# A change to a kernel

A Trainium2 kernel in raw Bass. Each change is traced through the code before it is run; then its result is given, and at the end why.

## The inputs

From the reference program:

~~~python
kernel_name = 'mk_decoder_postln_d1_seqx_r4_5b04f4'
~~~

The reference program's inputs, by name, type and shape:

~~~text
x: float32 [4, 512, 512]
ctx_1024: float32 [4, 64, 256]
L0_attn_w_qkv: float32 [1536, 512]
L0_attn_w_swiglu: float32 [4096, 512]
L0_attn_w_out: float32 [512, 2048]
L0_xattn_Wq: float32 [512, 512]
L0_xattn_bq: float32 [512]
L0_xattn_Wk: float32 [256, 512]
L0_xattn_bk: float32 [512]
L0_xattn_Wv: float32 [256, 512]
L0_xattn_bv: float32 [512]
L0_xattn_Wkv_dca: float32 [256, 1024]
L0_xattn_bkv_dca: float32 [1024]
L0_xattn_qn_w: float32 [32]
L0_xattn_qn_b: float32 [32]
L0_xattn_kn_w: float32 [32]
L0_xattn_kn_b: float32 [32]
L0_xattn_kn_dca_w: float32 [32]
L0_xattn_kn_dca_b: float32 [32]
L0_xattn_Wo: float32 [512, 512]
L0_xattn_bo: float32 [512]
L0_ffn_weight: float32 [512, 512]
L0_ffn_scale: float32 [512]
L0_ffn_expert_masks: float32 [32, 512, 512]
L0_ffn_router_w: float32 [32, 512]
~~~

## The kernel

This version passes the check below. Parts that the changes do not touch are left out, as marked.

~~~python
import numpy as np
import concourse.bass as bass
from concourse import mybir
from contextlib import ExitStack
fp32 = mybir.dt.float32
fp32r = mybir.dt.float32r
bf16 = mybir.dt.bfloat16
i32 = mybir.dt.int32
u32 = mybir.dt.uint32
ALU = mybir.AluOpType
ACT = mybir.ActivationFunctionType
AX = mybir.AxisListType
P = 128
NBATCH = 4
S = 512
T = NBATCH * S
D = 512
DC = D // P
EPS_RMS = 1.1920929e-07
EPS_CUM = 1e-6
def this(i, n, m):
# ... lines 22 to 55 stand in the diff
        xsq_made = sem("a_xsq_made")
        xsq_add = sem("a_xsq_add")
        x_ms = sem("a_x_ms")
# ... lines 59 to 76 stand in the diff
                return wh[:, n], wl[:, n]
            return xyh[:, :, n * S:(n + 1) * S], xyl[:, :, n * S:(n + 1) * S]
        def half(buf, par, c):
            return buf[:, par * DC + c, :]
        def tokens(buf, b, c):
# ... lines 82 to 108 stand in the diff
                    for j in range(N_PROJ):
                        which, c = j // DC, j % DC
# ... lines 111 to 119 stand in the diff
                            xh, xl = tokens(xyh, b, kc), tokens(xyl, b, kc)
                            nc.tensor.matmul(out, wh[:, w, kc, cols], xl, start=kc == 0, stop=False)
                            nc.tensor.matmul(out, wh[:, w, kc, cols], xh, start=False, stop=False)
                            mm = nc.tensor.matmul(out, wl[:, w, kc, cols], xh, start=False, stop=kc == DC - 1)
                        mm.then_inc(proj, 1)
                        if j == DC + 2 or j == 2 * DC + 2:
                            w = j // DC - 1
                            pe.wait_ge(sq_add, this(b, N_ADD, 3 * w + 3))
                            pe.wait_ge(c_scaled, last(b, N_C, 3 * w + 1))
                            mean_square(bank[6 + w], sqsum[:, w]).then_inc(ms_made, 1)
        @block.scalar
        def _(act):
            def root(dst, src, sem, value):
                nc.scalar.activation(dst, src, ACT.Ln, bias=eps[:, 0:1]).then_inc(sem, 1)
# ... lines 134 to 176 stand in the diff
                pool.wait_ge(xsq_made, n + 1)
                if n >= 2:
                    pool.wait_ge(x_ms, n - 1)
                nc.gpsimd.tensor_tensor(sq[:, 0:2], sq[:, 0:2], sq[:, 2:4], ALU.add).then_inc(xsq_add, 1)
                pool.wait_ge(xsq_add, 2 * n + 1)
                nc.gpsimd.tensor_tensor(sqsum[:, n % 2], sq[:, 0], sq[:, 1], ALU.add).then_inc(xsq_add, 1)
            pool.wait_ge(x_ms, NBATCH)
            with pool.Fori(0, NBATCH // 2) as pair:
                for par in range(2):
                    b = pair * 2 + par
                    for w, buf in enumerate((kbuf, qbuf)):
                        for c in range(1, DC):
                            pool.wait_ge(kq_read, this(b, N_KQ, DC * w + c + 1))
                            if c == 1:
                                pool.wait_ge(ms_made, last(b, 2, w + 1))
                            else:
                                pool.wait_ge(sq_add, this(b, N_ADD, 3 * w + c - 1))
                            nc.gpsimd.tensor_tensor(sqsum[:, w], sq[:, DC * w] if c == 1 else sqsum[:, w],
                                                    sq[:, DC * w + c], ALU.add).then_inc(sq_add, 1)
                    for w, buf in enumerate((kbuf, qbuf)):
                        pool.wait_ge(c_scaled, this(b, N_C, 3 * w + 3))
# ... lines 198 to 247 stand in the diff
    FC = FE // P
    STEPS = 2 * NBATCH
    N_UV, N_OUT = FC * STEPS, 4 * STEPS
    with ExitStack() as held:
        def sb(name, shape, dtype):
            return held.enter_context(nc.sbuf_tensor(name, shape, dtype))
        def sem(name):
# ... lines 255 to 276 stand in the diff
        def passes(eng, body):
            with eng.Fori(0, NE // 2 - 1) as i:
                body(i, False)
            body(NE // 2 - 1, True)
# ... lines 281 to 303 stand in the diff
                w, b = s // NBATCH, s % NBATCH
                for c in range(FC):
                    pe.wait_ge(h_done, of(i, N_UV, FC, s - 1, c + 1))
                    for g in range(2):
                        out = bank[2 * c + g][:, :]
                        cols = slice(c * P, (c + 1) * P)
                        for kc in range(DC):
                            y_hi, y_lo = yh[:, kc, b * S:(b + 1) * S], yl[:, kc, b * S:(b + 1) * S]
                            nc.tensor.matmul(out, sh[w][:, kc, g, cols], y_lo, start=kc == 0, stop=False)
                            nc.tensor.matmul(out, sh[w][:, kc, g, cols], y_hi, start=False, stop=False)
                            mm = nc.tensor.matmul(out, sl[w][:, kc, g, cols], y_hi, start=False, stop=kc == DC - 1)
                    mm.then_inc(uv_done, 1)
            def down(i, s):
                w = s // NBATCH
                pe.wait_ge(h_lo, of(i, N_UV, FC, s, FC))
                for n in range(4):
                    pe.wait_ge(added, of(i, N_OUT, 4, s - 1, n + 1))
                    out = bank[4 + n][:, :]
                    rows = slice(n * P, (n + 1) * P)
# ... lines 323 to 328 left out
            def body(i, final):
                for s in range(STEPS):
                    if s % NBATCH == 0:
                        pe.wait_ge(w_lo, 4 * i + 2 * (s // NBATCH) + 2)
                    up(i, s)
                    if s >= 1:
                        down(i, s - 1)
                down(i, STEPS - 1)
            passes(pe, body)
        def fetched(i, s, final):
            return s % NBATCH == 1 and not (final and s // NBATCH == 1)
        @block.scalar
# ... lines 341 to 350 stand in the diff
                        act.wait_ge(uv_done, of(i, N_UV, FC, s, c + 1))
                        act.wait_ge(h_done, of(i, N_UV, FC, s - 1, c + 1))
                        nc.scalar.activation(silu[:, c], bank[2 * c + 1][:, :], ACT.Silu).then_inc(silu_done, 1)
                    act.wait_ge(out_done, of(i, N_OUT, 4, s - 2, 4))
                    for c in range(FC):
                        act.wait_ge(h_done, of(i, N_UV, FC, s, c + 1))
                        nc.scalar.activation(hh[s % 2][:, c], hf[s % 2][:, c], ACT.Copy).then_inc(h_hi, 1)
                    if fetched(i, s, final):
                        w = s // NBATCH
                        act.wait_ge(out_done, of(i, N_OUT, 4, 4 * w - 1, 4))
                        split_hi(2 * i + w + 1, 1 - w)
            passes(act, body)
        @block.vector
# ... lines 364 to 383 stand in the diff
                        dve.wait_ge(silu_done, of(i, N_UV, FC, s, c + 1))
                        nc.vector.tensor_tensor(hf[s % 2][:, c], bank[2 * c][:, :], silu[:, c], ALU.mult).then_inc(h_done, 1)
                    for c in range(FC):
                        dve.wait_ge(h_hi, of(i, N_UV, FC, s, c + 1))
                        nc.vector.tensor_tensor(hl[s % 2][:, c], hf[s % 2][:, c], hh[s % 2][:, c].bitcast(fp32),
                                                ALU.subtract).then_inc(h_lo, 1)
                    if fetched(i, s, final):
                        split_lo(2 * i + s // NBATCH + 1, 1 - s // NBATCH)
                    if s >= 1:
                        add(i, s - 1)
                add(i, STEPS - 1)
            passes(dve, body)
H, HD = 16, 32
HC = P // HD
KM, KD = 48, 16
KT = KM + KD
# ... lines 400 to 403 left out
def stage_context(nc, ins, kT, vrows, head_mean, biases, wqh, wql, woh, wol, bank):
    with ExitStack() as held:
        def sb(name, shape, dtype):
            return held.enter_context(nc.sbuf_tensor(name, shape, dtype))
        def sem(name):
            return held.enter_context(nc.semaphore(name))
# ... lines 410 to 422 left out
        eps = sb("c_eps", [P, 1], fp32)
        w_in, b_in, q_in, o_in = sem("c_w_in"), sem("c_b_in"), sem("c_q_in"), sem("c_o_in")
        consts, zeroed, placed = sem("c_consts"), sem("c_zeroed"), sem("c_placed")
# ... lines 426 to 431 left out
        block = held.enter_context(nc.Block())
        SPANS = [(0, KM), (KM, KT)]
        @block.sync
        def _(sp):
            for n, name in enumerate(("wk_main", "wk_last")):
                sp.dma_start(wk[:, n], ins[name].rearrange("(c p) n -> p c n", p=P)).then_inc(w_in, 16)
            sp.dma_start(ctx[:, :, :, :], ins["ctxT"].rearrange("(c p) b k -> p c b k", p=P)).then_inc(w_in, 16)
            for n, name in enumerate(("wv_main", "wv_last")):
                sp.dma_start(wv[:, n], ins[name].rearrange("(c p) n -> p c n", p=P)).then_inc(w_in, 16)
            sp.dma_start(wq[:, :, :], ins["wq"].rearrange("(c p) n -> p c n", p=P)).then_inc(q_in, 16)
            sp.dma_start(wo[:, :, :], ins["wo"].rearrange("(c p) n -> p c n", p=P)).then_inc(o_in, 16)
        @block.gpsimd
        def _(pool):
# ... lines 445 to 449 left out
            for h in range(HC):
                rows = slice(h * HD, (h + 1) * HD)
# ... lines 452 to 462 left out
        def _(act):
# ... lines 464 to 469 left out
            for c in range(DC):
                act.wait_ge(k_var, c + 1)
                nc.scalar.activation(rstd[:, c], bank[4 + c % 2][:, 0:NBATCH * KT], ACT.Ln,
                                     bias=eps[:, 0:1]).then_inc(k_root, 1)
# ... lines 474 to 483 left out
        def _(dve):
# ... lines 485 to 500 left out
            for c in range(DC):
                src = bank[c % 2][:, 0:NBATCH * KT].rearrange("p (b k) -> p b k", k=KT)
# ... lines 503 to 512 left out
            src = kc[:, :, :].rearrange("p c (b k) -> p (c b) k", k=KT)
# ... lines 514 to 526 left out
        def _(pe):
# ... lines 528 to 560 left out
def stage_cross(nc, ins, acc, logits, kT, vrows, head_mean, biases, identity, wqh, wql, woh, wol, bank):
    PAIRS = H // 2
    NT = S // P
    NE = 32
# ... lines 565 to 567 left out
    with ExitStack() as held:
        def sb(name, shape, dtype=fp32):
            return held.enter_context(nc.sbuf_tensor(name, shape, dtype))
        def sem(name):
            return held.enter_context(nc.semaphore("x_" + name))
# ... lines 573 to 588 left out
        eps = sb("x_eps", [P, 2])
        io_in, consts, zeroed = sem("in"), sem("consts"), sem("zeroed")
# ... lines 591 to 596 left out
        block = held.enter_context(nc.Block())
        def at(b, name, m):
            return this(b, names[name], m)
        def before(b, name):
# ... lines 601 to 611 left out
        def _(sp):
            sp.dma_start(bo[:, :], ins["bo"].broadcast_to([P, D])).then_inc(io_in, 16)
            sp.dma_start(router[:, :, :], ins["routerT"].rearrange("(c p) e -> p c e", p=P)).then_inc(io_in, 16)
# ... lines 615 to 859 left out
NE = 32
NT = T // P
NSLOT = NT + NE - 1
def stage_route(nc, acc, logits, pos, top, tile_expert, sorted_x, bank):
    with ExitStack() as held:
        def sb(name, shape, dtype=fp32):
            return held.enter_context(nc.sbuf_tensor("r_" + name, shape, dtype))
        def sem(name):
            return held.enter_context(nc.semaphore("r_" + name))
# ... lines 869 to 874 left out
        ones = sb("ones", [P, P], bf16)
# ... lines 876 to 880 left out
        tiles, end, base = sb("tiles", [P, NE]), sb("end", [P, NE]), sb("base", [P, NE])
# ... lines 882 to 884 left out
        consts, steps_done, exps, counted, placed = (sem("consts"), sem("steps"), sem("exps"), sem("counted"),
                                                     sem("placed"))
        ready, scattered = sem("ready"), sem("scattered")
        block = held.enter_context(nc.Block())
# ... lines 889 to 909 left out
        def _(act):
            act.wait_ge(exps, 1)
            nc.scalar.activation(ex[:, :, :], ex[:, :, :], ACT.Exp).then_inc(exps, 1)
        @block.tensor
        def _(pe):
            pe.wait_ge(consts, N_CONST)
            pe.wait_ge(placed, 1)
            flat = onehot_b[:, :, :].rearrange("p n e -> p (n e)")
            nc.tensor.matmul(bank[0][:, :], below[:, :], flat, start=True, stop=True).then_inc(counted, 1)
            nc.tensor.matmul(bank[1][:, :], ones[:, :], flat, start=True, stop=True).then_inc(counted, 1)
        @block.vector
        def _(dve):
# ... lines 922 to 944 left out
            src, dst = total, run_a
            k = 1
            while k < NT:
# ... lines 948 to 950 left out
                src, dst = dst, (run_b if dst is run_a else run_a)
# ... lines 952 to 969 left out
def stage_experts(nc, ins, tile_expert, identity, sorted_x, sorted_y, bank):
    maskT, w_ffnT = ins["maskT"], ins["w_ffnT"]
    RING = 4
    with ExitStack() as held:
        def sb(name, shape, dtype=fp32):
            return held.enter_context(nc.sbuf_tensor("e_" + name, shape, dtype))
        def sem(name):
            return held.enter_context(nc.semaphore("e_" + name))
# ... lines 978 to 983 left out
        m_in, x_in, y_out = ([sem(f"{k}{i}") for i in range(RING)] for k in ("m_in", "x_in", "y_out"))
        counted = ("masked", "turned", "x_copied", "y", "y_copied")
        s = {k: sem(k) for k in counted}
        block = held.enter_context(nc.Block())
# ... lines 988 to 999 left out
        def rows(dram, t):
            return dram[bass.ds(t * P, P), :] if type(t) is not int else dram[t * P:(t + 1) * P, :]
        @block.sync
        def _(sp):
            sp.dma_start(m[RING - 1][:, :, :], w_ffnT.rearrange("(c p) n -> p c n", p=P)).then_inc(t_in, 16)
            def body(t, r):
                e = sp.value_load(tile_expert[0:1, bass.ds(t, 1)], min_val=0, max_val=NE - 1)
                sp.wait_ge(s["turned"], freed(t))
                sp.dma_start(xs[r][:, :], rows(sorted_x, t)).then_inc(x_in[r], 16)
                sp.wait_ge(s["y"], freed(t))
                if r == RING - 1:
                    sp.wait_ge(t_steps, 2)
                sp.dma_start(m[r][:, :, :], maskT[bass.ds(e, 1)].rearrange("o (c p) n -> p (o c) n", p=P)
                             ).then_inc(m_in[r], 16)
            passes(sp, body)
        @block.gpsimd
        def _(pool):
            for k in counted:
                pool.sem_inc(s[k], RING)
            for o in y_out:
                pool.sem_inc(o, 16)
        @block.vector
        def _(dve):
            dve.wait_ge(t_in, 16)
            nc.vector.tensor_scalar(low[:, :, :], m[RING - 1][:, :, :], -0.25, None, ALU.is_lt).then_inc(t_steps, 1)
            nc.vector.tensor_scalar(ternary[:, :, :], m[RING - 1][:, :, :], 0.25, None, ALU.is_gt).then_inc(t_steps, 1)
            dve.wait_ge(t_steps, 2)
            nc.vector.tensor_tensor(ternary[:, :, :], ternary[:, :, :], low[:, :, :], ALU.subtract).then_inc(t_steps, 1)
            dve.wait_ge(t_steps, 3)
            def body(t, r):
                dve.wait_ge(m_in[r], arrived(t, r))
                nc.vector.tensor_tensor(m[r][:, :, :], m[r][:, :, :], ternary[:, :, :], ALU.mult).then_inc(s["masked"], 1)
            passes(dve, body)
        @block.scalar
        def _(act):
# ... lines 1035 to 1053 left out
        def _(pe):
# ... lines 1055 to 1073 left out
def stage_last(nc, ins, out, acc, pos, top, sorted_y):
    RING = 4
    with ExitStack() as held:
        def sb(name, shape, dtype=fp32):
            return held.enter_context(nc.sbuf_tensor("l_" + name, shape, dtype))
        def sem(name):
            return held.enter_context(nc.semaphore("l_" + name))
        y = [sb(f"y{i}", [P, D]) for i in range(RING)]
        scale = sb("scale", [P, D])
        stats, moments, rstd, eps = (sb("stats", [P, NT, 6]), sb("moments", [P, NT, 2]), sb("rstd", [P, NT]),
                                     sb("eps", [P, 1]))
        scale_in, eps_set = sem("scale_in"), sem("eps_set")
        y_in = [sem(f"y_in{i}") for i in range(RING)]
        scaled, summed, stat, moment, root, normed, out_done = (
            sem(k) for k in ("scaled", "summed", "stat", "moment", "root", "normed", "out_done"))
        block = held.enter_context(nc.Block())
        @block.gpsimd
        def _(pool):
            nc.gpsimd.memset(eps[:, :], EPS_LN).then_inc(eps_set, 1)
            def gather(n):
                if n >= RING:
                    pool.wait_ge(summed, n - RING + 1)
                nc.gpsimd.indirect_dma_start(
                    out=y[n % RING][:, :], out_offset=None, in_=sorted_y,
                    in_offset=bass.IndirectOffsetOnAxis(ap=pos[:, n:n + 1], axis=0)).then_inc(y_in[n % RING], 16)
            for n in range(RING - 1):
                gather(n)
            pool.wait_ge(scale_in, 16)
            for n in range(NT):
                if n + RING - 1 < NT:
                    gather(n + RING - 1)
                pool.wait_ge(y_in[n % RING], 16 * (n // RING + 1))
                nc.gpsimd.tensor_tensor(y[n % RING][:, :], y[n % RING][:, :], scale[:, :], ALU.mult).then_inc(scaled, 1)
        @block.vector
        def _(dve):
            def finish(n):
                dve.wait_ge(root, 2 * n + 2)
                nc.vector.tensor_scalar(acc[:, n], acc[:, n], moments[:, n, 0:1], rstd[:, n:n + 1],
                                        ALU.subtract, ALU.mult).then_inc(normed, 1)
            for n in range(NT):
                dve.wait_ge(scaled, n + 1)
                nc.vector.scalar_tensor_tensor(acc[:, n], y[n % RING][:, :], top[:, n:n + 1], acc[:, n],
                                               ALU.mult, ALU.add).then_inc(summed, 1)
                dve.wait_ge(summed, n + 1)
                nc.vector.bn_stats(stats[:, n], acc[:, n]).then_inc(stat, 1)
                dve.wait_ge(stat, n + 1)
                nc.vector.bn_aggr(moments[:, n], stats[:, n]).then_inc(moment, 1)
                if n >= 1:
                    finish(n - 1)
            finish(NT - 1)
        @block.scalar
        def _(act):
            act.wait_ge(eps_set, 1)
            for n in range(NT):
                act.wait_ge(moment, n + 1)
                nc.scalar.activation(rstd[:, n:n + 1], moments[:, n, 1:2], ACT.Ln, bias=eps[:, 0:1]).then_inc(root, 1)
                act.wait_ge(root, 2 * n + 1)
                nc.scalar.activation(rstd[:, n:n + 1], rstd[:, n:n + 1], ACT.Exp, scale=-0.5).then_inc(root, 1)
        @block.sync
        def _(sp):
            sp.dma_start(scale[:, :], ins["scale"].broadcast_to([P, D])).then_inc(scale_in, 16)
            for n in range(NT):
# ... lines 1136 to 1158 stand in the diff
            return held.enter_context(nc.sbuf_tensor(name, shape, dtype))
        pairs = [held.enter_context(nc.psum_tensor(f"bank{i}", [P, 2, 512], fp32)) for i in range(4)]
        bank = [pairs[i // 2][:, i % 2, :] for i in range(8)]
        acc = sb("acc", [P, NT, D])
        identity = sb("identity", [P, P])
        logits = sb("logits", [P, NT, NE])
        pos, top = sb("pos", [P, NT], u32), sb("top", [P, NT])
# ... lines 1166 to 1179 stand in the diff
            kT, vrows = of_part("kT", [P, DC, NBATCH * KT]), of_part("vrows", [P, NBATCH, D])
            head_mean, biases = of_part("head_mean", [P, P]), of_part("biases", [P, 6, DC])
            weights = [of_part(name, [P, DC, D], fp32r) for name in ("wqh", "wql", "woh", "wol")]
            stage_context(nc, ins, kT, vrows, head_mean, biases, *weights, bank)
            stage_cross(nc, ins, acc, logits, kT, vrows, head_mean, biases, identity, *weights, pairs)
        stage_route(nc, acc, logits, pos, top, tile_expert, sorted_x, bank)
        stage_experts(nc, ins, tile_expert, identity, sorted_x, sorted_y, bank)
        stage_last(nc, ins, out, acc, pos, top, sorted_y)
def layouts(given):
    g = {name: np.asarray(a) for name, a in given.items()}
    def keys_values(w):
# ... lines 1191 to 1204 left out
    ins = dict(
        x=g["x"].reshape(T, D), xT=g["x"].transpose(0, 2, 1),
        wqkvT=g["L0_attn_w_qkv"].reshape(3, D, D).transpose(0, 2, 1),
        wsT=g["L0_attn_w_swiglu"].reshape(2, parts, inner // parts, DC, P).transpose(1, 4, 3, 0, 2),
        woT=g["L0_attn_w_out"].reshape(D, parts, inner // parts // P, P).transpose(1, 3, 2, 0),
# ... lines 1210 to 1215 left out
def kernel(**inputs):
# ... lines 1217 to 1220 left out
    ins = {name: nc.dram_tensor(f"in_{name}_dram", a.shape, mybir.dt.from_np(a.dtype), kind="ExternalInput").ap()
# ... lines 1222 to 1226 left out
~~~

## The check

Each version is built for the chip and then run in the instruction-level simulator with its race detector on. The run must end, and the outputs must be finite and agree with the reference within bounds. A version can fail by a data race, a semaphore race, a deadlock, NaN or inf, wrong values, a read of memory that it has not written, or a refusal by the build. The simulator fills memory that was never written with NaN and refuses most reads of bytes that still belong to an earlier tile.

## Change 1, to the kernel above

~~~diff
--- before.py
+++ after.py
@@ -22,34 +22,37 @@
     return n * (i + 1) + m
 def last(i, n, m):
     return n * i + m
-def stage_qkv(nc, ins, xyh, xyl, scratch, bank):
+def swiglu_weights(w, n):
+    return w[:, n].rearrange("p c (u f) -> p c u f", u=2), w[:, 2, 2 * n:2 * n + 2]
+def stage_qkv(nc, ins, xyh, xyl, wh, wl, acc, bank):
     xT, wqkvT = ins["xT"], ins["wqkvT"]
-    LOADS = [("w", 1), ("x", 0), ("w", 0), ("w", 2), ("x", 1), ("x", 2), ("x", 3)]
+    LOADS = [("x", 0), ("x", 1), ("x", 2), ("w", 1), ("x", 3), ("w", 0), ("w", 2)]
     RING = 6
     K, Q, V = 0, 1, 2
     W_OF = {K: 1, Q: 0, V: 2}
-    N_PROJ, N_KQ, N_ADD, N_C, N_ROOT, N_STEP = 3 * DC, 2 * DC, 6, 6, 4, 9 * DC
+    N_PROJ, N_KQ, N_ADD, N_C, N_ROOT = 3 * DC, 2 * DC, 6, 6, 4
+    DOWN = 20
+    HALF = 2 * DC
     with ExitStack() as held:
         def sb(name, shape, dtype):
             return held.enter_context(nc.sbuf_tensor(name, shape, dtype))
+        sems = []
         def sem(name):
-            return held.enter_context(nc.semaphore(name))
-        raw = scratch[:, 0:2 * DC, :].rearrange("p (n c) t -> p n c t", c=DC)
-        sq = scratch[:, 2 * DC:4 * DC, :]
-        wh = sb("a_wh", [P, 3, DC, D], fp32r)
-        wl = sb("a_wl", [P, 3, DC, D], fp32r)
+            sems.append(nc.alloc_semaphore(name))
+            return sems[-1]
+        sq = acc[:, 2 * DC:4 * DC, :]
+        raw_s, raw_o = acc[:, HALF:HALF + DC, :], acc[:, HALF + DC:HALF + DC + 2, :]
         qbuf = sb("a_q", [P, 2 * DC, S], fp32)
         kbuf = sb("a_k", [P, 2 * DC, S], fp32)
-        vbuf = sb("a_v", [P, 2, S], fp32)
-        wcum = sb("a_wcum", [P, 2, S], fp32)
-        kvcum = sb("a_kvcum", [P, 2, S], fp32)
+        vbuf = sb("a_v", [P, DC, S], fp32)
         sqsum = sb("a_sqsum", [P, 2, S], fp32)
         rx = sb("a_r", [P, NBATCH, S], fp32)
         ckq = sb("a_ckq", [P, 2, S], fp32)
         mean_w = sb("a_mean", [P, P], fp32)
-        eps = sb("a_eps", [P, 1], fp32)
-        raw0_in = sem("a_raw0_in")
-        raw1_in = sem("a_raw1_in")
+        eps = sb("a_eps", [P, 2], fp32)
+        raw = [buf[:, n * DC:(n + 1) * DC, :] for buf, n in
+               ((acc, 0), (acc, 1), (kbuf, 0), (kbuf, 1), (qbuf, 0), (qbuf, 1), (acc, 3))]
+        raw_in = [sem(f"a_raw{l}_in") for l in range(len(LOADS))]
         consts = sem("a_consts")
         hi_made = sem("a_hi_made")
         lo_made = sem("a_lo_made")
@@ -59,18 +62,25 @@
         x_root = sem("a_x_root")
         proj = sem("a_proj")
         kq_read = sem("a_kq_read")
-        kq_copied = sem("a_kq_copied")
         sq_add = sem("a_sq_add")
         ms_made = sem("a_ms_made")
         c_scaled = sem("a_c_scaled")
         c_root = sem("a_c_root")
         normed = sem("a_normed")
         exped = sem("a_exped")
-        y_steps = sem("a_y_steps")
+        v_scaled, v_weighed, v_summed = sem("a_v_scaled"), sem("a_v_weighed"), sem("a_v_summed")
+        w_summed = sem("a_w_summed")
+        divisor, log, inverse = sem("a_divisor"), sem("a_log"), sem("a_inverse")
+        terms, y_made, y_hi, y_lo = sem("a_terms"), sem("a_y_made"), sem("a_y_hi"), sem("a_y_lo")
+        next_in, next_hi, next_lo = sem("a_next_in"), sem("a_next_hi"), sem("a_next_lo")
+        x_rows_in = sem("a_x_rows_in")
         block = held.enter_context(nc.Block())
-        raw_in = [raw0_in, raw1_in]
-        looped = [(proj, N_PROJ), (kq_read, N_KQ), (kq_copied, N_KQ), (sq_add, N_ADD), (ms_made, 2),
-                  (c_scaled, N_C), (c_root, N_ROOT), (normed, N_KQ), (exped, N_KQ), (y_steps, N_STEP)]
+        looped = [(proj, N_PROJ), (kq_read, N_KQ), (sq_add, N_ADD), (ms_made, 2),
+                  (c_scaled, N_C), (c_root, N_ROOT), (normed, N_KQ), (exped, N_KQ), (v_scaled, DC),
+                  (v_weighed, DC), (v_summed, DC), (w_summed, DC), (divisor, DC), (log, DC),
+                  (inverse, DC), (terms, 2 * DC), (y_made, DC), (y_hi, DC), (y_lo, DC)]
+        def end(n):
+            return this(NBATCH - 1, n, n)
         def split_target(l):
             kind, n = LOADS[l]
             if kind == "w":
@@ -82,27 +92,27 @@
             return buf[:, c, bass.ds(b * S, S)]
         @block.sync
         def _(sp):
-            seen = 0
             for l, (kind, n) in enumerate(LOADS):
-                if l >= 2:
-                    sp.wait_ge(lo_made, l - 1)
-                    if LOADS[l - 2][0] == "x":
-                        seen += 1
-                        sp.wait_ge(xsq_made, seen)
                 src = wqkvT[n] if kind == "w" else xT[n]
-                sp.dma_start(raw[:, l % 2], src.rearrange("(c p) t -> p c t", p=P)).then_inc(raw_in[l % 2], 16)
+                sp.dma_start(raw[l], src.rearrange("(c p) t -> p c t", p=P)).then_inc(raw_in[l], 16)
+            sp.wait_ge(lo_made, len(LOADS))
+            sp.wait_ge(xsq_made, NBATCH)
+            sp.dma_start(acc[:, 0:HALF, :], ins["x"][0:HALF * P, :].rearrange("(n p) d -> p n d", p=P)
+                         ).then_inc(x_rows_in, 16)
+            sp.wait_ge(sq_add, end(N_ADD))
+            sp.dma_start(raw_s.rearrange("p c (u f) -> p c u f", u=2), ins["wsT"][0]).then_inc(next_in, 16)
+            sp.dma_start(raw_o, ins["woT"][0]).then_inc(next_in, 16)
         @block.tensor
         def _(pe):
             def mean_square(out, src):
                 return nc.tensor.matmul(out[:, :], mean_w[:, :], src, start=True, stop=True)
-            pe.wait_ge(consts, 2)
+            pe.wait_ge(consts, 3)
             for n in range(NBATCH):
                 pe.wait_ge(xsq_add, 2 * n + 2)
                 if n >= 2:
                     pe.wait_ge(x_root, 2 * (n - 2) + 1)
                 mean_square(bank[6 + n % 2], sqsum[:, n % 2]).then_inc(x_ms, 1)
             pe.wait_ge(x_root, 2 * NBATCH)
-            pe.wait_ge(lo_made, len(LOADS))
             with pe.Fori(0, NBATCH // 2) as pair:
                 for par in range(2):
                     b = pair * 2 + par
@@ -111,9 +121,12 @@
                         if j < 2:
                             pe.wait_ge(kq_read, last(b, N_KQ, 7 + j))
                         elif j < RING:
-                            pe.wait_ge(y_steps, last(b, N_STEP, 9 * (j - 2) + 1))
+                            pe.wait_ge(v_scaled, last(b, DC, j - 1))
                         else:
                             pe.wait_ge(kq_read, this(b, N_KQ, j - RING + 1))
+                        if j % DC == 0:
+                            pe.wait_ge(lo_made, LOADS.index(("w", W_OF[which])) + 1)
+                            pe.wait_ge(lo_made, LOADS.index(("x", NBATCH - 1)) + 1)
                         out = bank[j % RING][:, :]
                         w, cols = W_OF[which], slice(c * P, (c + 1) * P)
                         for kc in range(DC):
@@ -134,43 +147,67 @@
                 act.wait_ge(sem, value)
                 nc.scalar.activation(dst, dst, ACT.Exp, scale=-0.5).then_inc(sem, 1)
             nc.scalar.preload_act_table_set("natural_log_exp_and_others")
-            act.wait_ge(consts, 2)
+            act.wait_ge(consts, 3)
             xs = 0
             for l, (kind, n) in enumerate(LOADS):
-                act.wait_ge(raw_in[l % 2], 16 * (l // 2 + 1))
+                act.wait_ge(raw_in[l], 16)
                 hi, _ = split_target(l)
-                nc.scalar.activation(hi, raw[:, l % 2], ACT.Copy).then_inc(hi_made, 1)
+                nc.scalar.activation(hi, raw[l], ACT.Copy).then_inc(hi_made, 1)
                 if kind == "x":
                     if xs:
                         act.wait_ge(xsq_add, 2 * xs)
-                    nc.scalar.activation(sq[:, 0:DC, :], raw[:, l % 2], ACT.Square).then_inc(xsq_made, 1)
+                    nc.scalar.activation(sq[:, 0:DC, :], raw[l], ACT.Square).then_inc(xsq_made, 1)
                     xs += 1
             for n in range(NBATCH):
                 act.wait_ge(x_ms, n + 1)
                 root(rx[:, n], bank[6 + n % 2][:, :], x_root, 2 * n + 1)
             act.wait_ge(xsq_add, 2 * NBATCH)
+            act.wait_ge(lo_made, len(LOADS))
+            def log_of(b, par, c):
+                act.wait_ge(divisor, this(b, DC, c + 1))
+                nc.scalar.activation(half(qbuf, par, c), half(kbuf, par, c), ACT.Ln, scale=2.0 ** -DOWN).then_inc(log, 1)
+            def inverse_of(b, par, c):
+                act.wait_ge(log, this(b, DC, c + 1))
+                nc.scalar.activation(half(qbuf, par, c), half(qbuf, par, c), ACT.Exp, scale=-1.0,
+                                     bias=eps[:, 1:2]).then_inc(inverse, 1)
+            def gate_step(b, par, n):
+                if n < DC:
+                    log_of(b, par, n)
+                if 1 <= n <= DC:
+                    inverse_of(b, par, n - 1)
+            def batch(b, par, before):
+                for j in range(2 * DC):
+                    buf, c = (kbuf, qbuf)[j // DC], j % DC
+                    act.wait_ge(proj, this(b, N_PROJ, j + 1))
+                    if j == 0:
+                        act.wait_ge(sq_add, last(b, N_ADD, 6))
+                        act.wait_ge(v_scaled, last(b, DC, 1))
+                    nc.scalar.activation(half(buf, par, c), bank[j % RING][:, :], ACT.Copy)
+                    nc.scalar.activation(sq[:, j], bank[j % RING][:, :], ACT.Square).then_inc(kq_read, 1)
+                    if before is not None:
+                        gate_step(*before, j)
+                for w, buf in enumerate((kbuf, qbuf)):
+                    act.wait_ge(c_scaled, this(b, N_C, 3 * w + 2))
+                    root(ckq[:, w], ckq[:, w], c_root, this(b, N_ROOT, 2 * w + 1))
+                    for c in range(DC):
+                        act.wait_ge(normed, this(b, N_KQ, DC * w + c + 1))
+                        nc.scalar.activation(half(buf, par, c), half(buf, par, c), ACT.Exp,
+                                             scale=(1.0, -1.0)[w]).then_inc(exped, 1)
             with act.Fori(0, NBATCH // 2) as pair:
-                for par in range(2):
-                    b = pair * 2 + par
-                    for j in range(2 * DC):
-                        buf, c = (kbuf, qbuf)[j // DC], j % DC
-                        act.wait_ge(proj, this(b, N_PROJ, j + 1))
-                        if j == 0:
-                            act.wait_ge(sq_add, last(b, N_ADD, 6))
-                            act.wait_ge(y_steps, last(b, N_STEP, 1))
-                        nc.scalar.activation(half(buf, par, c), bank[j % RING][:, :], ACT.Copy).then_inc(kq_copied, 1)
-                        nc.scalar.activation(sq[:, j], bank[j % RING][:, :], ACT.Square).then_inc(kq_read, 1)
-                    for w, buf in enumerate((kbuf, qbuf)):
-                        act.wait_ge(c_scaled, this(b, N_C, 3 * w + 2))
-                        root(ckq[:, w], ckq[:, w], c_root, this(b, N_ROOT, 2 * w + 1))
-                        for c in range(DC):
-                            act.wait_ge(normed, this(b, N_KQ, DC * w + c + 1))
-                            nc.scalar.activation(half(buf, par, c), half(buf, par, c), ACT.Exp,
-                                                 scale=(1.0, -1.0)[w]).then_inc(exped, 1)
+                batch(pair * 2, 0, None)
+                batch(pair * 2 + 1, 1, (pair * 2, 0))
+                for n in range(DC + 1):
+                    gate_step(pair * 2 + 1, 1, n)
+            act.wait_ge(proj, end(N_PROJ))
+            act.wait_ge(next_in, 32)
+            nc.scalar.activation(swiglu_weights(wh, 0)[0], raw_s.rearrange("p c (u f) -> p c u f", u=2),
+                                 ACT.Copy).then_inc(next_hi, 1)
+            nc.scalar.activation(swiglu_weights(wh, 0)[1], raw_o, ACT.Copy).then_inc(next_hi, 1)
         @block.gpsimd
         def _(pool):
             nc.gpsimd.memset(mean_w[:, :], 1.0 / D).then_inc(consts, 1)
-            nc.gpsimd.memset(eps[:, :], EPS_RMS).then_inc(consts, 1)
+            nc.gpsimd.memset(eps[:, 0:1], EPS_RMS).then_inc(consts, 1)
+            nc.gpsimd.memset(eps[:, 1:2], -DOWN * float(np.log(2.0))).then_inc(consts, 1)
             for sem, n in looped:
                 pool.sem_inc(sem, n)
             for n in range(NBATCH):
@@ -198,50 +235,79 @@
                         for c in range(DC):
                             nc.gpsimd.tensor_tensor(half(buf, par, c), half(buf, par, c), ckq[:, w],
                                                     ALU.mult).then_inc(normed, 1)
+            pool.wait_ge(next_hi, 2)
+            for n, raw_w in enumerate((raw_s.rearrange("p c (u f) -> p c u f", u=2), raw_o)):
+                nc.gpsimd.tensor_tensor(swiglu_weights(wl, 0)[n], raw_w, swiglu_weights(wh, 0)[n].bitcast(fp32),
+                                        ALU.subtract).then_inc(next_lo, 1)
+            pool.wait_ge(x_rows_in, 16)
         @block.vector
         def _(dve):
             for l in range(len(LOADS)):
                 dve.wait_ge(hi_made, l + 1)
                 hi, lo = split_target(l)
-                nc.vector.tensor_tensor(lo, raw[:, l % 2], hi.bitcast(fp32), ALU.subtract).then_inc(lo_made, 1)
+                nc.vector.tensor_tensor(lo, raw[l], hi.bitcast(fp32), ALU.subtract).then_inc(lo_made, 1)
             dve.wait_ge(x_root, 2 * NBATCH)
             with dve.Fori(0, NBATCH // 2) as pair:
                 for par in range(2):
                     b = pair * 2 + par
                     r = rx[:, bass.ds(b, 1), :].rearrange("p o t -> p (o t)")
-                    for w in range(2):
+                    def mean_of_normed(w):
                         dve.wait_ge(ms_made, this(b, 2, w + 1))
                         dve.wait_ge(normed, last(b, N_KQ, DC * w + DC))
                         nc.vector.tensor_tensor(ckq[:, w], bank[6 + w][:, :], r, ALU.mult).then_inc(c_scaled, 1)
                         dve.wait_ge(c_scaled, this(b, N_C, 3 * w + 1))
                         nc.vector.tensor_tensor(ckq[:, w], ckq[:, w], r, ALU.mult).then_inc(c_scaled, 1)
+                    def factor(w):
                         dve.wait_ge(c_root, this(b, N_ROOT, 2 * w + 2))
                         nc.vector.tensor_tensor(ckq[:, w], ckq[:, w], r, ALU.mult).then_inc(c_scaled, 1)
-                    for c in range(DC):
-                        h = c % 2
-                        st = lambda m: this(b, N_STEP, 9 * c + m)
-                        expk, expq = half(kbuf, par, c), half(qbuf, par, c)
+                    def sums(c):
+                        expk, v = half(kbuf, par, c), vbuf[:, c]
                         dve.wait_ge(proj, this(b, N_PROJ, 2 * DC + c + 1))
-                        nc.vector.tensor_tensor(vbuf[:, h], bank[(2 * DC + c) % RING][:, :], r, ALU.mult).then_inc(y_steps, 1)
+                        dve.wait_ge(y_lo, last(b, DC, c + 1))
+                        nc.vector.tensor_tensor(v, bank[(2 * DC + c) % RING][:, :], r, ALU.mult).then_inc(v_scaled, 1)
                         dve.wait_ge(exped, this(b, N_KQ, c + 1))
-                        nc.vector.tensor_tensor_scan(wcum[:, h], expk, expk, EPS_CUM, ALU.add, ALU.bypass).then_inc(y_steps, 1)
-                        dve.wait_ge(y_steps, st(1))
-                        nc.vector.tensor_tensor(vbuf[:, h], vbuf[:, h], expk, ALU.mult).then_inc(y_steps, 1)
-                        dve.wait_ge(y_steps, st(3))
-                        nc.vector.tensor_tensor_scan(kvcum[:, h], vbuf[:, h], vbuf[:, h], 0.0, ALU.add, ALU.bypass).then_inc(y_steps, 1)
+                        dve.wait_ge(v_scaled, this(b, DC, c + 1))
+                        nc.vector.tensor_tensor(v, v, expk, ALU.mult).then_inc(v_weighed, 1)
+                        dve.wait_ge(v_weighed, this(b, DC, c + 1))
+                        nc.vector.tensor_tensor_scan(expk, expk, expk, EPS_CUM, ALU.add, ALU.bypass).then_inc(w_summed, 1)
+                        nc.vector.tensor_tensor_scan(v, v, v, 0.0, ALU.add, ALU.bypass).then_inc(v_summed, 1)
+                    def divide_by(c):
+                        expk = half(kbuf, par, c)
                         dve.wait_ge(exped, this(b, N_KQ, DC + c + 1))
-                        nc.vector.scalar_tensor_tensor(wcum[:, h], expq, 1.0, wcum[:, h], ALU.add, ALU.mult).then_inc(y_steps, 1)
-                        dve.wait_ge(y_steps, st(5))
-                        nc.vector.reciprocal(wcum[:, h], wcum[:, h]).then_inc(y_steps, 1)
-                        dve.wait_ge(y_steps, st(6))
-                        nc.vector.tensor_tensor(kvcum[:, h], kvcum[:, h], wcum[:, h], ALU.mult).then_inc(y_steps, 1)
+                        dve.wait_ge(w_summed, this(b, DC, c + 1))
+                        nc.vector.scalar_tensor_tensor(expk, half(qbuf, par, c), 1.0, expk, ALU.add, ALU.mult
+                                                       ).then_inc(divisor, 1)
+                    def gate(c):
+                        v, d, i = vbuf[:, c], half(kbuf, par, c), half(qbuf, par, c)
+                        dve.wait_ge(inverse, this(b, DC, c + 1))
+                        dve.wait_ge(v_summed, this(b, DC, c + 1))
+                        nc.vector.scalar_tensor_tensor(d, d, -1.0, i, ALU.mult, ALU.mult).then_inc(terms, 1)
+                        nc.vector.tensor_tensor(v, v, i, ALU.mult).then_inc(terms, 1)
                         dve.wait_ge(proj, this(b, N_PROJ, N_PROJ))
-                        dve.wait_ge(y_steps, st(7))
-                        nc.vector.tensor_copy(tokens(xyh, b, c), kvcum[:, h]).then_inc(y_steps, 1)
-                        dve.wait_ge(y_steps, st(8))
-                        nc.vector.tensor_tensor(tokens(xyl, b, c), kvcum[:, h], tokens(xyh, b, c).bitcast(fp32),
-                                                ALU.subtract).then_inc(y_steps, 1)
-def stage_swiglu(nc, ins, yh, yl, acc, zero_filled, bank):
+                        dve.wait_ge(terms, this(b, 2 * DC, 2 * c + 2))
+                        nc.vector.scalar_tensor_tensor(v, d, 2.0, v, ALU.add, ALU.mult).then_inc(y_made, 1)
+                        dve.wait_ge(y_made, this(b, DC, c + 1))
+                        nc.vector.tensor_copy(tokens(xyh, b, c), v).then_inc(y_hi, 1)
+                        dve.wait_ge(y_hi, this(b, DC, c + 1))
+                        nc.vector.tensor_tensor(tokens(xyl, b, c), v, tokens(xyh, b, c).bitcast(fp32),
+                                                ALU.subtract).then_inc(y_lo, 1)
+                    mean_of_normed(0)
+                    factor(0)
+                    sums(0)
+                    mean_of_normed(1)
+                    sums(1)
+                    factor(1)
+                    sums(2)
+                    divide_by(0)
+                    sums(3)
+                    for c in range(1, DC):
+                        divide_by(c)
+                        if c >= 2:
+                            gate(c - 2)
+                    gate(DC - 2)
+                    gate(DC - 1)
+    nc.clear_and_free_semaphores(sems)
+def stage_swiglu(nc, ins, yh, yl, wh, wl, acc, identity, zeros, sorted_x, bank):
     x, wsT, woT = ins["x"], ins["wsT"], ins["woT"]
     NE = 8
     FE = 2048 // NE
@@ -255,22 +321,22 @@
             return held.enter_context(nc.semaphore(name))
         raw_s = sb("f_raw_s", [P, DC, 2, FE], fp32)
         raw_o = sb("f_raw_o", [P, FC, D], fp32)
-        sh = [sb(f"f_sh{i}", [P, DC, 2, FE], fp32r) for i in range(2)]
-        sl = [sb(f"f_sl{i}", [P, DC, 2, FE], fp32r) for i in range(2)]
-        oh = [sb(f"f_oh{i}", [P, FC, D], fp32r) for i in range(2)]
-        ol = [sb(f"f_ol{i}", [P, FC, D], fp32r) for i in range(2)]
+        sh, oh = zip(*(swiglu_weights(wh, i) for i in range(2)))
+        sl, ol = zip(*(swiglu_weights(wl, i) for i in range(2)))
         silu = sb("f_silu", [P, FC, S], fp32)
         hf = [sb(f"f_h{i}", [P, FC, S], fp32) for i in range(2)]
         hh = [sb(f"f_hh{i}", [P, FC, S], fp32r) for i in range(2)]
         hl = [sb(f"f_hl{i}", [P, FC, S], fp32r) for i in range(2)]
         x_in, s_in, o_in = sem("f_x_in"), sem("f_s_in"), sem("f_o_in")
-        x_doubled = sem("f_x_doubled")
+        x_doubled, zeroed, zero_filled = sem("f_x_doubled"), sem("f_zeroed"), sem("f_zero_filled")
         w_hi, w_lo = sem("f_w_hi"), sem("f_w_lo")
         uv_done, silu_done, h_done = sem("f_uv_done"), sem("f_silu_done"), sem("f_h_done")
         h_hi, h_lo = sem("f_h_hi"), sem("f_h_lo")
         out_done, added = sem("f_out_done"), sem("f_added")
         credit = [(uv_done, N_UV), (silu_done, N_UV), (h_done, N_UV), (h_hi, N_UV), (h_lo, N_UV),
                   (out_done, N_OUT), (added, N_OUT)]
+        first = [(s_in, 16), (o_in, 16), (w_hi, 2), (w_lo, 2)]
+        HALF = T // P // 2
         block = held.enter_context(nc.Block())
         def of(i, n, per, s, m):
             return this(i, n, per * s + m) if s >= 0 else last(i, n, per * (s + STEPS) + m)
@@ -281,23 +347,34 @@
         @block.sync
         def _(sp):
             def load(e, free):
-                if free is not None:
-                    sp.wait_ge(w_lo, free)
+                sp.wait_ge(w_lo, free)
                 sp.dma_start(raw_s[:, :, :, :], wsT[e] if type(e) is int else
                              wsT[bass.ds(e, 1)].rearrange("o p c u f -> p (o c) u f")).then_inc(s_in, 16)
                 sp.dma_start(raw_o[:, :, :], woT[e] if type(e) is int else
                              woT[bass.ds(e, 1)].rearrange("o p c f -> p (o c) f")).then_inc(o_in, 16)
-            load(0, None)
-            sp.dma_start(acc[:, :, :], x.rearrange("(n p) d -> p n d", p=P)).then_inc(x_in, 16)
+            sp.dma_start(acc[:, HALF:, :], x[HALF * P:, :].rearrange("(n p) d -> p n d", p=P)).then_inc(x_in, 16)
             def body(i, final):
                 for half in range(1 if final else 2):
                     load(2 * i + half + 1, 2 * (2 * i + half + 1))
             passes(sp, body)
+            sp.wait_ge(zeroed, 1)
+            sp.dma_start(sorted_x.rearrange("(n p) d -> p n d", p=P),
+                         zeros[:, :].unsqueeze(1).broadcast_to([P, sorted_x.shape[0] // P, D])).then_inc(zero_filled, 16)
             sp.wait_ge(zero_filled, 16)
         @block.gpsimd
         def _(pool):
-            for s, n in credit:
+            for s, n in credit + first:
                 pool.sem_inc(s, n)
+            nc.gpsimd.memset(zeros[:, :], 0.0).then_inc(zeroed, 1)
+            nc.gpsimd.memset(identity[:, :], 1.0).then_inc(zeroed, 1)
+            pool.wait_ge(zeroed, 2)
+            nc.gpsimd.affine_select(out=identity[:, :], in_=identity[:, :], compare_op=ALU.is_equal, fill=0.0,
+                                    base=0, pattern=[[1, P]], channel_multiplier=-1).then_inc(zeroed, 1)
+            for n in range(NBATCH):
+                if n == NBATCH // 2:
+                    pool.wait_ge(x_in, 16)
+                rows = acc[:, 4 * n:4 * n + 4, :]
+                nc.gpsimd.tensor_scalar(rows, rows, 2.0, None, ALU.mult).then_inc(x_doubled, 1)
         @block.tensor
         def _(pe):
             def up(i, s):
@@ -341,10 +418,9 @@
         def _(act):
             def split_hi(e, w):
                 act.wait_ge(s_in, 16 * e + 16)
-                nc.scalar.activation(sh[w][:, :, :, :], raw_s[:, :, :, :], ACT.Copy).then_inc(w_hi, 1)
+                nc.scalar.activation(sh[w], raw_s[:, :, :, :], ACT.Copy).then_inc(w_hi, 1)
                 act.wait_ge(o_in, 16 * e + 16)
-                nc.scalar.activation(oh[w][:, :, :], raw_o[:, :, :], ACT.Copy).then_inc(w_hi, 1)
-            split_hi(0, 0)
+                nc.scalar.activation(oh[w], raw_o[:, :, :], ACT.Copy).then_inc(w_hi, 1)
             def body(i, final):
                 for s in range(STEPS):
                     for c in range(FC):
@@ -364,20 +440,17 @@
         def _(dve):
             def split_lo(e, w):
                 dve.wait_ge(w_hi, 2 * e + 1)
-                nc.vector.tensor_tensor(sl[w][:, :, :, :], raw_s[:, :, :, :], sh[w][:, :, :, :].bitcast(fp32),
+                nc.vector.tensor_tensor(sl[w], raw_s[:, :, :, :], sh[w].bitcast(fp32),
                                         ALU.subtract).then_inc(w_lo, 1)
                 dve.wait_ge(w_hi, 2 * e + 2)
-                nc.vector.tensor_tensor(ol[w][:, :, :], raw_o[:, :, :], oh[w][:, :, :].bitcast(fp32),
+                nc.vector.tensor_tensor(ol[w], raw_o[:, :, :], oh[w].bitcast(fp32),
                                         ALU.subtract).then_inc(w_lo, 1)
             def add(i, s):
+                dve.wait_ge(x_doubled, min(s + 1, NBATCH))
                 for n in range(4):
                     a = acc[:, (s % NBATCH) * 4 + n, :]
                     dve.wait_ge(out_done, of(i, N_OUT, 4, s, n + 1))
                     nc.vector.tensor_tensor(a, bank[4 + n][:, :], a, ALU.add).then_inc(added, 1)
-            split_lo(0, 0)
-            dve.wait_ge(x_in, 16)
-            nc.vector.tensor_scalar(acc[:, :, :], acc[:, :, :], 2.0, None, ALU.mult).then_inc(x_doubled, 1)
-            dve.wait_ge(x_doubled, 1)
             def body(i, final):
                 for s in range(STEPS):
                     for c in range(FC):
@@ -1136,23 +1209,6 @@
                 sp.wait_ge(normed, n + 1)
                 sp.dma_start(out[n * P:(n + 1) * P, :], acc[:, n]).then_inc(out_done, 16)
             sp.wait_ge(out_done, 16 * NT)
-def stage_constants(nc, identity, zeros, sorted_x, zero_filled):
-    with nc.semaphore("k_ones") as ones, nc.semaphore("k_zeroed") as zeroed, nc.Block() as block:
-        @block.gpsimd
-        def _(pool):
-            nc.gpsimd.memset(identity[:, :], 1.0).then_inc(ones, 1)
-            pool.wait_ge(ones, 1)
-            nc.gpsimd.affine_select(out=identity[:, :], in_=identity[:, :], compare_op=ALU.is_equal, fill=0.0,
-                                    base=0, pattern=[[1, P]], channel_multiplier=-1).then_inc(ones, 1)
-            pool.wait_ge(ones, 2)
-        @block.vector
-        def _(dve):
-            nc.vector.memset(zeros[:, :], 0.0).then_inc(zeroed, 1)
-        @block.sync
-        def _(sp):
-            sp.wait_ge(zeroed, 1)
-            sp.dma_start(sorted_x.rearrange("(n p) d -> p n d", p=P),
-                         zeros[:, :].unsqueeze(1).broadcast_to([P, NSLOT, D])).then_inc(zero_filled, 16)
 def build(nc, out, ins):
     with ExitStack() as held:
         def sb(name, shape, dtype=fp32):
@@ -1166,14 +1222,14 @@
         tile_expert = sb("tile_expert", [1, NSLOT], i32)
         sorted_x = nc.dram_tensor("sorted_x", [NSLOT * P, D], fp32, kind="Internal").ap()
         sorted_y = nc.dram_tensor("sorted_y", [NSLOT * P, D], fp32, kind="Internal").ap()
-        zero_filled = held.enter_context(nc.semaphore("zero_filled"))
         with ExitStack() as part:
             xyh = part.enter_context(nc.sbuf_tensor("xyh", [P, DC, T], fp32r))
             xyl = part.enter_context(nc.sbuf_tensor("xyl", [P, DC, T], fp32r))
-            stage_qkv(nc, ins, xyh, xyl, acc, bank)
+            wh = part.enter_context(nc.sbuf_tensor("wh", [P, 3, DC, D], fp32r))
+            wl = part.enter_context(nc.sbuf_tensor("wl", [P, 3, DC, D], fp32r))
+            stage_qkv(nc, ins, xyh, xyl, wh, wl, acc, bank)
             zeros = part.enter_context(nc.sbuf_tensor("zeros", [P, D], fp32))
-            stage_constants(nc, identity, zeros, sorted_x, zero_filled)
-            stage_swiglu(nc, ins, xyh, xyl, acc, zero_filled, bank)
+            stage_swiglu(nc, ins, xyh, xyl, wh, wl, acc, identity, zeros, sorted_x, bank)
         with ExitStack() as part:
             def of_part(name, shape, dtype=fp32):
                 return part.enter_context(nc.sbuf_tensor(name, shape, dtype))
~~~

### Trace

1. Hunks in order.
 - Helper `swiglu_weights`; the `stage_qkv` signature; `LOADS` reordered; `sq`, `raw_s`, `raw_o` and seven `raw` places carved from `acc`, `kbuf` and `qbuf`; `vbuf` grows to DC rows; `wcum` and `kvcum` go; `eps` gets two columns; semaphores come from `alloc_semaphore`.
 - `kq_copied` and `y_steps` go; per-step semaphores come, with credits in `looped`.
 - Sync: all loads at once, then x rows and the first swiglu weights.
 - Tensor: bank waits move to `v_scaled`; `lo_made` waits per projection.
 - Scalar: `log_of`, `inverse_of`, delayed gate steps, high split of the next weights.
 - GpSimd: `eps` column 1, low split, `x_rows_in`.
 - Vector: split into `sums`, `divide_by`, `gate`; then `clear_and_free_semaphores`.
 - `stage_swiglu`: weights alias `wh`/`wl`, credits `first`, x doubled on GpSimd, constants and zero fill moved in.
 - `stage_constants` removed; `build` allocates `wh` and `wl`.

2. Space, in bytes per partition during qkv. `acc` 32768, identity 512, logits 2048, pos and top 128, tile_expert 188: 35644. `xyh`, `xyl` 65536: 101180. `wh`, `wl` 49152: 150332. `qbuf`, `kbuf` 32768: 183100. `vbuf` 8192, `sqsum` 4096, `rx` 8192, `ckq` 4096, mean 512, eps 8: 208196. The Trainium skill's SBUF page gives about 208 KiB usable, 212992, so it fits. Swiglu is 150332 + 2048 + 12288 + 4096 + 24576 = 193340. It fits too.

3. Do the seven load places collide? The places are x0 `acc[0:4]`, x1 `acc[4:8]`, x2 `kbuf[0:4]`, w1 `kbuf[4:8]`, x3 `qbuf[0:4]`, w0 `qbuf[4:8]`, w2 `acc[12:16]`. The x squares use `sq[:, 0:DC]`, which is `acc[8:12]`. All are disjoint. `sq[:, 4:8]` overlaps w2, but the scalar engine first meets `act.wait_ge(lo_made, len(LOADS))`, which also frees `kbuf` and `qbuf`. The x squares there are freed by `act.wait_ge(xsq_add, 2 * NBATCH)`.

4. Can the x rows land over a live raw tile? `acc[0:8]` is read by Copy, Square and the vector subtract. Sync waits `lo_made` 7 and `xsq_made` 4, covering all three. `raw_s` is `acc[8:12]` and `raw_o` `acc[12:14]`; the squares there are last read by the adds. `end(N_ADD)` is 6*4+6 = 30, and credit 6 plus 24 adds is exactly 30.

5. Does the projection wait name the right load? K uses w1, index 3, value 4, then x3, index 4, value 5. Q needs w0, value 6; V needs w2, value 7. x0 to x2 precede value 5. Closed.

6. Bank ring. For j = 2..5 the bank's last user is V with c = j-2; `last(b, DC, j - 1)` asks c+1 scaled in the previous batch. At b = 0, j = 5 asks for 4, met by credit 4. Each `v_scaled` increment sits on the instruction that reads the bank. For j = 6, `kq_read` 1 of this batch frees bank 0.

7. Copy lost its increment: can someone read `half(buf)` early? GpSimd multiplies it after `c_scaled` 3w+3, which descends from `ms_made`, `sq_add` and the `kq_read` of the Square after each Copy. The Trainium skill's PSUM page calls the ScalarE queue strict FIFO. The removed `kq_copied` had no waiter in the removed lines. Closed by `kq_read` on the Square.

8. Reuse of the halves. Batch b overwrites the half that batch b-2 held until `gate`. The scalar engine waits `v_scaled, last(b, DC, 1)`, an increment from `sums(0)` of b-1, issued after all of b-2's gates. The last reads of d and i in a gate are followed by vector's own waits on `terms` and `y_made`. At b = 2 the value is 9: credit 4, batch 0's four, then batch 1's first. Closed.

9. In-place chain on the vector engine. `v` is scaled, waited, multiplied by exp k, waited on `v_weighed`; only then does the scan overwrite `expk`. `divide_by` waits `w_summed` and the Q exp. `log_of` waits `divisor` before it overwrites `qbuf`; `inverse_of` waits `log`; `gate` waits `inverse` and `v_summed`. `terms` counts two per c: `this(b, 8, 2c+2)` asks for 2 past the credit at c = 0 and 8 at c = 3. `vbuf[c]` is rewritten only after `y_lo` of the earlier batch.

10. Values: Ln(D·2^-20), then Exp with scale -1 and bias -20·ln 2, gives 1/D. d becomes -D·i, and (d+2)·(v·i) is v·i·(2-D·i), one Newton step. The running product D is positive. `consts` 3 covers both eps columns.

11. Deadlock? Batch 0's logs run inside batch 1's copies.
 - j = 0 needs divide 0, which needs batch 0's Q exp, already issued. j = 1: divide 1, then inverse 0. j = 2: divide 2, issued before gate 0. j = 3: divide 3, after gate 0, which needs inverse 0, done. n = 4: inverse 3, then gate 3.
 - Projections of batch 1 up to j = 5 need `v_scaled` 1..4, all before any gate. `sums(3)` needs K exps and V projections, and the earlier batch's `y_lo`.
 - `factor(1)` needs the Q root, which needs `mean_of_normed(1)`, placed earlier. GpSimd's normalisation follows it, so divide 0 can run.
 - Batch 1 drains its five gate steps before batch 2. No cycle.

12. Next weights. The scalar engine waits `proj` 60 (credit 12 plus 48) before writing `wh[:, 0]` and `wh[:, 2, 0:2]`; GpSimd follows through `next_hi`. Shapes: `w[:, n]` is [P,4,512] to [P,4,2,256], and `raw_o` is [P,2,512]; `wsT[0]` and `woT[0]` match. `next_in` 32 is the sum of both DMAs. GpSimd touches SBUF only.

13. Does clearing the semaphores race with the next stage? The call comes after the block has closed, and every DMA increment has been waited in the block. What the builder emits around it is not printed; the verdict cannot rest on that. The same block boundary must order the swiglu DMA into `acc[8:16]` after GpSimd's low split.

14. Swiglu credits. `first` gives `s_in`, `o_in` 16 and `w_hi`, `w_lo` 2. Is the mix with DMA increments ambiguous? `load(1)` waits `w_lo` 2, credited last by GpSimd, so the credits precede the DMA; `split_hi(1)` waits 32. The tensor engine's first wait is 2 at i = 0, s = 0, and 4 at s = 4. The weights `fetched` at s = 1 go to index 1, disjoint `wh[:, 1]` and `wh[:, 2, 2:4]`.

15. Doubling: chunks 0 and 1 are in place from the earlier stage; `x_in` 16 is waited at n = 2. Vector `add` waits `min(s + 1, NBATCH)`, matching chunk s % 4. Zeros are memset first, so `zeroed` 1 covers them; identity is selected after `zeroed` 2. The zero fill is waited by `zero_filled` 16.

16. Weighing: no fault is established. The riskiest new access is the scalar engine's rewriting of `kbuf`/`qbuf` halves that gates still use, closed by `act.wait_ge(v_scaled, last(b, DC, 1))`. The leftover doubt is the explicit semaphore clear, whose instructions are not printed. Forecast: it passes.

Verdict before the run: it passes the check (chance of passing: 83 in 100).

### Result

The version failed with a semaphore race.

~~~text
SemaphoreRace: SP (I-1509) increments semaphore 100:f_x_in from 0 to 16 but is not ordered after Pool (I-1505), which cleared it: on hardware the increment may land before that and be discarded.
~~~

## Trying a fix

The message says that SP (I-1509) raises semaphore 100, `f_x_in`, from 0 to 16 with no order after Pool (I-1505), which cleared it. The change added `nc.clear_and_free_semaphores(sems)` after the closed block. Pool clears the `a_` semaphores, and `stage_swiglu` then takes freed numbers. SP's first act there is the DMA into `acc[:, HALF:, :]` on `x_in`, with no wait. The earlier block's end precedes the clear, so it cannot order SP after it. The credits do not help either: another engine's `wait_ge` may read a stale count before the clear. Step 13 raised this question and left it open. All four other engines must therefore pass Pool's clear before any reuse. A handshake at the clear covers all of them; a wait before the one DMA would not.

~~~diff
--- before.py
+++ after.py
@@ -307,5 +307,22 @@
                     gate(DC - 2)
                     gate(DC - 1)
-    nc.clear_and_free_semaphores(sems)
+    with nc.semaphore("a_cleared") as cleared:
+        nc.clear_and_free_semaphores(sems)
+        with nc.Block() as block:
+            @block.gpsimd
+            def _(pool):
+                pool.sem_inc(cleared, 1)
+            @block.sync
+            def _(sp):
+                sp.wait_ge(cleared, 1)
+            @block.tensor
+            def _(pe):
+                pe.wait_ge(cleared, 1)
+            @block.scalar
+            def _(act):
+                act.wait_ge(cleared, 1)
+            @block.vector
+            def _(dve):
+                dve.wait_ge(cleared, 1)
 def stage_swiglu(nc, ins, yh, yl, wh, wl, acc, identity, zeros, sorted_x, bank):
     x, wsT, woT = ins["x"], ins["wsT"], ins["woT"]
~~~

`cleared` is taken before the other numbers are freed, so it is not one of them. Pool raises it after the clear in its own program order, and each other engine waits for 1 before entering `stage_swiglu`. That orders the DMA on `f_x_in` and every later wait or increment. No SBUF is added, only one semaphore. The remaining risks are how the builder orders the clear against the previous block and a second fault hidden in the new swiglu start. Chance of passing: 82 in 100.

The patched version passed the check.

The run confirms that ordering every engine after Pool's clear ends the reported race; the patched version was not run on a chip. The patch cures it, keeping the whole change. It holds four engines, where the message named SP alone: no run shows a stale wait on the others, and none tested their waits singly. The patch also adds a block whose own end stands after the clear, and no run separates what the waits order from what that block's boundary orders. It gives up any overlap of the clear with swiglu's start. The printed code has no second such clear.

## Why change 1 failed

The rule that decides the case, that an increment landing after a clear of the same semaphore must be ordered after that clear, is the message's. The code shows the freeing and the new semaphores after it; that the number is reused is read from the message.

Before the change the qkv semaphores came from `held.enter_context(nc.semaphore(name))`, with no explicit clear printed, and swiglu's first load had no wait either. What the builder did at their exit is not printed.

Had the increment been wiped, `pool.wait_ge(x_in, 16)` would never be met. A chip would be exposed too: the Trainium skill's overview says engines run in parallel and synchronize only through semaphores. A lost increment there is not run.

The trace in hindsight. Step 13 asked the right question and set it aside with "What the builder emits around it is not printed". The word "free" in the call's name was not followed: freed numbers can go to the next `nc.semaphore(name)` calls, which stand in `stage_swiglu` right after the clear. Step 14 checked the credits in `first`, but those are Pool increments, behind Pool's own clear in its program. It did not ask which increment comes from another engine without first waiting on Pool. The printed SP block answers that: the `x_in` load comes first, and `x_in` is absent from `first`. By contrast `load` begins with `sp.wait_ge(w_lo, free)`. That wait orders `load` after Pool's credits only if it cannot pass on a count left from before the clear, so step 14's "so the credits precede the DMA" rested on the same open question.

Step 13 also leaned on "The same block boundary". For the swiglu DMA after GpSimd's low split that holds, but the clear stands after the old block's end. Step 16 called the clear a leftover doubt and ranked a closed access above it.

To carry over. When a change clears and frees semaphores between two blocks, list the semaphores allocated afterwards and find any engine whose first increment of one, or first wait on one, does not descend from the clear; a handshake after the clear that holds the other engines orders them all.
